# A change to a kernel

A Trainium2 kernel in raw Bass. Each change is traced through the code before it is run; then its result is given, and at the end why.

## The kernel

This version passes the check below. Parts that the changes do not touch are left out, as marked.

~~~python
from contextlib import ExitStack
import numpy as np
import concourse.bass as bass
from concourse import mybir
F32 = mybir.dt.float32
F32R = mybir.dt.float32r
ALU = mybir.AluOpType
ACT = mybir.ActivationFunctionType
BATCH, SEQ, HID = 2, 512, 512
HEADS, HEAD_DIM, STATE, GROUPS, TAPS = 128, 64, 128, 8, 4
INTER = HEADS * HEAD_DIM
P = 128
CHUNKS = SEQ // P
LATER = CHUNKS - 1
KT = HID // P
UNITS = INTER // GROUPS // P
PAIR = P // HEAD_DIM
GH = HEADS // GROUPS
HALF = UNITS // 2
ALL = GROUPS * UNITS
GROUP_TILES = 2 + 2 * UNITS
NEXT_B, NEXT_C = 12, 15
TILES = 2 + GROUPS * GROUP_TILES - 2
NORM_EPS = 1e-5
DT_MAX = 100.0
RAW, SPLIT, RING = 3, 3, 4
# ... lines 27 to 29 left out
def reached(eng, semaphore, value):
    if not isinstance(value, int) or value > 0:
        eng.wait_ge(semaphore, value)
# ... lines 33 to 47 left out
def splits_of(g, last, j):
    ahead = unit(g, last, j + 2)
# ... lines 50 to 55 left out
def build(nc, x, w_in, w_dt, conv_bc, unit_cols, dt_bias, a_log, w_out, w_dense, lora_a, lora_b, probs,
          bias, out):
    scratch = lambda name, shape: nc.dram_tensor(name, shape, F32, kind="Internal").ap()
    sums_dram = scratch("sums_dram", [BATCH * ALL, PAIR * SEQ])
# ... lines 60 to 66 stand in the diff
        sb = lambda name, shape, dt=F32: ctx.enter_context(nc.sbuf_tensor(name, shape, dt))
# ... lines 68 to 76 stand in the diff
        buffers = (sb("raw", [P, RAW, KT, P]), sb("w_high", [P, SPLIT, KT, P], F32R),
                   sb("w_low", [P, SPLIT, KT, P], F32R), tap_bc, cols, sb("bc_conv", [P, 2, BATCH, SEQ]),
                   sb("hs", [P, 2, BATCH, SEQ]), sb("scores", [P, 2, BATCH, PAIR, CHUNKS, P]),
                   sb("grown_rows", [P, BATCH, LATER, P]))
# ... lines 81 to 114 stand in the diff
        stats = sb("stats", [P, TB, 6])
        moments = sb("moments", [P, TB, 2])
        std, rstd = sb("std", [P, TB]), sb("rstd", [P, TB])
        wdt = sb("wdt", [P, KT, P])
        wdt_high, wdt_low = sb("wdt_high", [P, KT, P], F32R), sb("wdt_low", [P, KT, P], F32R)
        dtb, alog, a_neg = sb("dtb", [P, 1]), sb("alog", [P, 1]), sb("a_neg", [P, 1])
        ones, warm = sb("ones", [P, P]), sb("warm", [P, 1])
        big = lambda name: sb(name, [P, BATCH, CHUNKS * P])
# ... lines 123 to 133 stand in the diff
                             "high_ready", "low_ready"))
        (wdt_ready, a_exp_ready, a_ready, dt_product, z_ready, abs_ready, exp_ready, one_ready, log_ready,
         inverse_ready, lost_ready, ratio_ready, log1p_ready, softplus_ready, dt_ready, dta_ready,
         sums_ready, grown_ready, chunk_ready,
         decay_ready) = (
            sem(n) for n in ("wdt_ready", "a_exp_ready", "a_ready", "dt_product", "z_ready", "abs_ready", "exp_ready",
# ... lines 140 to 147 stand in the diff
            for tb in range(CHUNKS):
                sp.dma_start(xt[:, tb], x_tokens[:, tb]).then_inc(x_in[tb], 16)
            sp.dma_start(wdt[:].rearrange("p k f -> p (k f)"), w_dt).then_inc(small_in, 16)
            for tb in range(CHUNKS, TB):
                sp.dma_start(xt[:, tb], x_tokens[:, tb]).then_inc(x_in[tb], 16)
            sp.dma_start(dtb[:], dt_bias).then_inc(small_in, 16)
            sp.dma_start(alog[:], a_log).then_inc(small_in, 16)
            for t in range(RAW):
# ... lines 156 to 165 stand in the diff
                sp.wait_ge(w_low_ready, t + 1 - RAW)
                sp.dma_start(raw[:, t % RAW].rearrange("p k f -> p (k f)"), w_in[t]).then_inc(raw_in[t % RAW], 16)
            sp.dma_start(mixed[:], x_tokens).then_inc(mixed_in, 16)
            for b in range(BATCH):
                sp.wait_ge(sums_ready, b + 1)
                sp.dma_start(by_head(sums_dram)[b], sums[:, b]).then_inc(sums_stored[b], 16)
                sp.wait_ge(grown_ready, b + 1)
                sp.dma_start(by_head(grown_dram)[b], grown[:, b]).then_inc(grown_stored[b], 16)
                sp.wait_ge(chunk_ready, b + 1)
                sp.dma_start(chunk_by_head[b], chunk_decay[:, b]).then_inc(tables_stored[b], 16)
# ... lines 176 to 179 left out
            for b in range(BATCH):
                sp.wait_ge(table_ready, 3 * (b + 1))
                sp.dma_start(table_dram[b].rearrange("p g n -> p (g n)"),
                             table[:, b].rearrange("p g k n -> p (g k n)"))\
                  .then_inc(tables_stored[b], 16)
            for b in range(BATCH):
                sp.dma_start(scores[:, 1, b].rearrange("p r c l -> p (r c l)"),
                             sums_dram[b * ALL + 1].partition_broadcast(P)).then_inc(sums_in[1][b], 16)
            for b in range(BATCH):
                sp.wait_ge(grown_stored[b], 16)
                rows = grown_dram[b * ALL].rearrange("(r n) -> r n", r=PAIR)
# ... lines 191 to 203 stand in the diff
            pool.affine_select(out=ident[:], in_=ident[:], compare_op=ALU.not_equal, fill=1.0, base=0,
                               pattern=[[-1, P]], channel_multiplier=1).then_inc(ident_ready, 1)
            pool.affine_select(out=causal[:], in_=causal[:], compare_op=ALU.is_ge, fill=0.0, base=0,
                               pattern=[[1, P]], channel_multiplier=-1).then_inc(causal_ready, 1)
            for t in range(SPLIT + 2):
# ... lines 209 to 221 stand in the diff
                    pe.wait_ge(low_ready, tb + 1 - TURNS)
                for k in range(KT):
                    mm = pe.transpose(bank[tb % TURNS][:, k * P:(k + 1) * P], xn[:, tb % 2, k * P:(k + 1) * P],
                                      ident[:])
                mm.then_inc(turned, 1)
            def dt_of(b):
                pe.wait_ge(low_ready, CHUNKS * (b + 1))
                for k in range(KT):
                    pe.matmul(bank[4 + b][:], wdt_high[:, k], x_high[:, b, k], start=(k == 0), stop=False)
# ... lines 231 to 243 stand in the diff
                for k in range(KT):
                    pe.matmul(to, w_high[:, t, k], x_high[:, b, k], start=(k == 0), stop=False)
                    pe.matmul(to, w_high[:, t, k], x_low[:, b, k], start=False, stop=False)
                    mm = pe.matmul(to, w_low[:, t, k], x_high[:, b, k], start=False, stop=(k == KT - 1))
                mm.then_inc(projected, 1)
            def turn_table(i):
# ... lines 250 to 252 left out
                if i >= 2:
                    pe.wait_ge(table_ready, i - 1)
                for c in range(CHUNKS):
                    mm = pe.transpose(bank[4 + i % 2][:, c * P:(c + 1) * P], src[:, b, c * P:(c + 1) * P], ident[:])
# ... lines 257 to 266 left out
            turn_table(0)
            for b in range(BATCH):
# ... lines 269 to 277 stand in the diff
                s.wait_ge(moments_ready, tb + 1)
                s.activation(std[:, tb:tb + 1], moments[:, tb, 1:2], ACT.Sqrt, bias=eps_col[:]).then_inc(std_ready, 1)
            def high_of(tb):
                b, c = tb // CHUNKS, tb % CHUNKS
                s.wait_ge(turned, tb + 1)
                s.activation(x_high[:, b, :, c * P:(c + 1) * P],
                             bank[tb % TURNS][:].rearrange("p (k t) -> p k t", k=KT),
                             ACT.Copy).then_inc(high_ready, 1)
            def exp_of(b):
# ... lines 287 to 289 left out
                s.activation(small[:, b], small[:, b], ACT.Exp, scale=-1.0).then_inc(exp_ready, 1)
            def log_of(b):
                s.wait_ge(one_ready, b + 1)
                s.activation(logged[:, b], one_plus[:, b], ACT.Ln).then_inc(log_ready, 1)
# ... lines 294 to 300 stand in the diff
                    std_of(tb)
                if tb >= 2:
                    high_of(tb - 2)
                if tb == 4:
                    s.wait_ge(small_in, 48)
                    s.activation(wdt_high[:], wdt[:], ACT.Copy).then_inc(wdt_ready, 1)
            s.activation(a_neg[:], alog[:], ACT.Exp).then_inc(a_exp_ready, 1)
            for t in range(SPLIT):
                s.wait_ge(raw_in[t], 16)
                s.activation(w_high[:, t], raw[:, t], ACT.Copy).then_inc(w_high_ready, 1)
# ... lines 311 to 316 left out
            def bc_tap0(t, src):
                s.wait_ge(projected, BATCH * (t + 1))
                s.activation(bc_conv[:, t], src, ACT.Identity, scale=tap_bc[:, t, TAPS - 1:TAPS],
                             bias=tap_bc[:, t, TAPS:TAPS + 1]).then_inc(bc_tap0_ready, 1)
# ... lines 321 to 324 left out
            def table_of(i):
                b, kind = i // 3, i % 3
                s.wait_ge(table_turned, i + 1)
                s.activation(table[:, b, :, kind].rearrange("p g (h c) -> p c g h", c=CHUNKS),
                             bank[4 + i % 2].rearrange("p (c g h) -> p c g h", c=CHUNKS, g=2 * GROUPS),
                             ACT.Copy).then_inc(table_ready, 1)
            def growth(b):
                s.wait_ge(sums_ready, b + 1)
                s.activation(grown[:, b], sums[:, b], ACT.Exp).then_inc(grown_ready, 1)
                for c in range(CHUNKS):
                    at = slice(c * P, (c + 1) * P)
                    op = s.activation(decay[:, b, at], sums[:, b, at], ACT.Exp, bias=sums[:, b, at.stop - 1:at.stop],
                                      scale=-1.0)
                op.then_inc(decay_ready, 1)
                s.wait_ge(grown_ready, b + 1)
                s.activation(chunk_decay[:, b], grown[:, b, P - 1::P], ACT.Copy).then_inc(chunk_ready, 1)
# ... lines 341 to 349 stand in the diff
            growth(0)
# ... lines 351 to 353 left out
            s.wait_ge(cols_in[0], 16)
# ... lines 355 to 363 stand in the diff
                v.wait_ge(x_in[tb], 16)
# ... lines 365 to 368 left out
            def rstd_of(tb):
                v.wait_ge(std_ready, tb + 1)
                v.reciprocal(rstd[:, tb:tb + 1], std[:, tb:tb + 1]).then_inc(rstd_ready, 1)
# ... lines 372 to 472 left out
            for i in range(1, TAPS):
                bc_tap(i, 0, head_bank)
            for i in range(1, TAPS):
                bc_tap(i, 1, g_bank)
# ... lines 477 to 489 stand in the diff
    DT, SUMS, DECAY = range(3)
    with ExitStack() as ctx:
        sb = lambda name, shape, dt=F32: ctx.enter_context(nc.sbuf_tensor(name, shape, dt))
        sem = lambda name: ctx.enter_context(nc.semaphore(name))
# ... lines 494 to 498 left out
        y, square_sum = sb("y", [P, BATCH, SEQ]), sb("square_sum", [P, BATCH, SEQ])
        c_feat, bc = sb("c_feat", [P, BATCH, SEQ]), sb("bc", [P, BATCH, CHUNKS, P])
        acc = sb("acc", [P, TB, HID])
        grown = grown_rows
        xdecay = sb("xdecay", [P, BATCH, LATER, PAIR, HEAD_DIM])
        state = sb("state", [P, BATCH, LATER, PAIR, HEAD_DIM])
# ... lines 505 to 511 stand in the diff
                               for n in ("tables_in", "chunk_in"))
        names = ("gate_ready", "hs_ready", "turned", "xdt_ready", "xdecay_ready", "relu_ready", "exp_ready",
                 "scores_ready", "diag_done", "states_added", "state_link", "state_ready", "carried", "skip_added",
                 "carry_scaled", "y_sum", "y_ready", "y_high_ready", "y_low_ready", "squared", "square_added",
                 "out_high_ready", "out_low_ready")
# ... lines 517 to 527 stand in the diff
        xn_bank = [g_bank[:, 0], g_bank[:, 1]]
# ... lines 529 to 534 stand in the diff
                             "xt_turned", "xt_high_ready", "xt_ready",
                             "product", "biased", "result_ready", "stored2"))
        stats_link, dense_high_ready, dense_low_ready = (
            sem(n) for n in ("stats_link", "dense_high_ready", "dense_low_ready"))
# ... lines 539 to 542 left out
        def _(sp):
# ... lines 544 to 576 left out
            def body(g, last):
                for j in range(UNITS):
                    k = UNITS * g + j
                    ahead, second = unit(g, last, j + 1), unit(g, last, j + 2)
# ... lines 581 to 606 left out
                    if ahead:
                        for b in range(BATCH):
                            load_grown(ahead[2], b)
# ... lines 610 to 617 stand in the diff
            load_weight(0, place(0, 2))
# ... lines 619 to 621 left out
            for tb in range(TB):
                sp.wait_ge(ready, tb + 1)
                sp.dma_start(out_tokens[:, tb], mixed[:, tb]).then_inc(stored, 16)
            sp.wait_ge(stored, 16 * TB)
        @block.tensor
        def _(pe):
            def project(g, at, b, to):
# ... lines 629 to 631 left out
                for k in range(KT):
                    pe.matmul(to, w_high[:, slot, k], x_high[:, b, k], start=(k == 0), stop=False)
                    pe.matmul(to, w_high[:, slot, k], x_low[:, b, k], start=False, stop=False)
                    mm = pe.matmul(to, w_low[:, slot, k], x_high[:, b, k], start=False, stop=(k == KT - 1))
                mm.then_inc(projected, 1)
            def states(k, b):
                pe.wait_ge(xdecay_ready, BATCH * k + b + 1)
                for c in range(LATER):
                    mm = pe.matmul(head_bank[b][:, c * P:(c + 1) * P], b_tok[:, b, c],
                                   xdecay[:, b, c].rearrange("p r d -> p (r d)"), start=True, stop=True)
                mm.then_inc(states_added, 1)
            def diagonal(k, s, b):
# ... lines 644 to 647 left out
                for c in range(CHUNKS):
                    for r in range(PAIR):
                        mm = pe.matmul(d_bank[r * HEAD_DIM:(r + 1) * HEAD_DIM, b, c * P:(c + 1) * P],
                                       xdt[:, b, c, r], scores[:, s, b, r, c], start=True, stop=True)
                mm.then_inc(diag_done, 1)
            def carry(k, b):
                pe.wait_ge(state_ready, BATCH * k + b + 1)
                for c in range(LATER):
                    mm = pe.matmul(head_bank[b][:, c * P:(c + 1) * P], state[:, b, c].rearrange("p r d -> p (r d)"),
                                   c_feat[:, b, (c + 1) * P:(c + 2) * P], start=True, stop=True)
                mm.then_inc(carried, 1)
            def turn_hs(k, s, b):
                pe.wait_ge(hs_ready, k + 1)
                reached(pe, carry_scaled, BATCH * (k - 1) + b + 1)
                for c in range(CHUNKS):
                    mm = pe.transpose(head_bank[b][:, c * P:(c + 1) * P], hs[:, s, b, c * P:(c + 1) * P], ident[:])
                mm.then_inc(turned, 1)
            def bc_of(b, to):
                for c in range(CHUNKS):
                    at = slice(c * P, (c + 1) * P)
                    mm = pe.matmul(to[:, b, at], bc_conv[:, 0, b, at], bc_conv[:, 1, b, at], start=True, stop=True)
                mm.then_inc(bc_product, 1)
            def turn_b(b, to):
# ... lines 671 to 681 stand in the diff
                pe.matmul(out_bank[c], y_high[:, q, b, at], out_low[:, q], start=False, stop=False)
                return pe.matmul(out_bank[c], y_low[:, q, b, at], out_high[:, q], start=False, stop=(i == 1))
            def out_product(j, c):
                out_part(j, c, 0)
                out_part(j, c, 1).then_inc(out_done, 1)
            def turn_xn(tb):
# ... lines 688 to 690 left out
                for k in range(KT):
                    mm = pe.transpose(xn_bank[tb % 2][:, k * P:(k + 1) * P], xn[:, tb % 2, k * P:(k + 1) * P],
                                      ident[:])
                mm.then_inc(xt_turned, 1)
            def product_of(tb):
                to = product_bank[tb % len(product_bank)]
                pe.wait_ge(xt_ready, tb + 1)
                if tb == 0:
                    pe.wait_ge(dense_low_ready, KT)
                if tb in (2, 3):
                    pe.wait_ge(added, emptied(ALL + 1, tb - 2))
                if tb >= len(product_bank):
                    pe.wait_ge(ready, tb + 1 - len(product_bank))
                for k in range(KT):
                    high, low = xt_high[:, tb % SPLIT, k], xt_low[:, tb % SPLIT, k]
                    pe.matmul(to, high, dense_high[:, k], start=(k == 0), stop=False)
# ... lines 707 to 712 stand in the diff
                    out_product(j, c)
            def body(g, last):
                for j in range(UNITS):
                    k, s = UNITS * g + j, j % 2
                    ahead = unit(g, last, j + 1)
# ... lines 718 to 721 left out
                    if ahead:
                        pe.wait_ge(conv_ready, k + 1)
                        for b in range(BATCH):
                            reached(pe, added, emptied(k - 1, b))
                            project(ahead[0], x_at, b, x_bank[:, b])
                            if k == 0 and b == 0:
                                pe.wait_ge(b_tok_ready, 1)
                                turn_hs(0, 0, 0)
                                turn_hs(0, 0, 1)
                    if j == 0:
# ... lines 732 to 746 stand in the diff
                            pe.wait_ge(bc_ready, g + 2)
                        for b in range(BATCH):
                            project(ahead[0], x_at + 1, b, g_bank[:, b])
                    if j == 0:
                        pe.wait_ge(c_ready, g + 1)
# ... lines 752 to 762 left out
                    if j in (4, 5) and not last:
                        pe.wait_ge(gate_ready, BATCH * (k + 2))
                        for b in range(BATCH):
                            project(g, (NEXT_B, NEXT_C)[j - 4], b, g_bank[:, b])
                    if ahead:
                        for b in range(BATCH):
                            turn_hs(k + 1, (j + 1) % 2, b)
# ... lines 770 to 776 stand in the diff
                        bc_of(0, g_bank)
                        bc_of(1, g_bank)
                    if turn_over:
                        pe.wait_ge(gate_ready, BATCH * (k + 2))
                        turn_b(0, g_bank)
                        turn_b(1, g_bank)
            pe.wait_ge(bc_conv_ready, 2)
            for b in range(BATCH):
                project(0, 1, b, g_bank[:, b])
            pe.wait_ge(bc_silu, 1)
            turn_b(0, heads)
            turn_b(1, heads)
            pe.wait_ge(bc_silu, 2)
            for b in range(BATCH):
# ... lines 791 to 796 stand in the diff
                out_part(UNITS, c, 0)
            pe.wait_ge(y_low_ready, ALL)
# ... lines 799 to 805 stand in the diff
            turn_xn(0)
            turn_xn(1)
            product_of(0)
            for tb in range(2, TB):
# ... lines 810 to 813 left out
        def _(s):
# ... lines 815 to 833 left out
            def tap0(g, q, k):
# ... lines 835 to 838 left out
                s.activation(hs[:, q % 2], x_bank[:], ACT.Identity, scale=cols[:, q, TAPS - 1:TAPS],
                             bias=cols[:, q, TAPS:TAPS + 1]).then_inc(tap0_ready, 1)
            def bc_tap0(g, t):
                s.wait_ge(tap_bc_in, 16 * (g + 2))
                s.wait_ge(projected, BATCH * (tile_number(g, (NEXT_B, NEXT_C)[t]) + 1))
                s.activation(bc_conv[:, t], g_bank[:], ACT.Identity, scale=tap_bc[:, t, TAPS - 1:TAPS],
                             bias=tap_bc[:, t, TAPS:TAPS + 1]).then_inc(bc_tap0_ready, 1)
# ... lines 846 to 854 left out
            def keep_b(g, turned_b):
                s.wait_ge(b_turned, BATCH * (g + 1))
                reached(s, states_added, BATCH * UNITS * g)
                s.activation(b_tok[:].rearrange("p b c n -> p b (c n)"), turned_b[:, :, 0:LATER * P], ACT.Copy)\
                 .then_inc(b_tok_ready, 1)
            def keep_c(g):
                s.wait_ge(bc_silu, 2 * g + 2)
                reached(s, carried, BATCH * UNITS * g)
                s.activation(c_feat[:], bc_conv[:, 1], ACT.Copy).then_inc(c_ready, 1)
            def finish(g, q, k):
                s.wait_ge(y_ready, BATCH * (k + 1))
# ... lines 866 to 880 stand in the diff
                s.activation(std[:, at], moments[:, at, 1], ACT.Sqrt, bias=eps_col[:]).then_inc(ln_std_ready, 1)
            def body(g, last):
                for j in range(UNITS + 1 if last else UNITS):
                    k = UNITS * g + j
                    prev, now, ahead = (unit(g, last, j + i) for i in range(-1, 2))
                    splits = splits_of(g, last, j) if now else []
                    if now and j == 0:
# ... lines 888 to 893 stand in the diff
                        finish(*prev)
                    if now:
# ... lines 896 to 903 stand in the diff
                        high_part(*at)
                    if ahead:
                        differences(k + 1, ahead[0], ahead[1], 0)
# ... lines 907 to 915 left out
                    if ahead:
# ... lines 917 to 927 stand in the diff
            high_part(0, 3)
# ... lines 929 to 935 left out
            for b in range(BATCH):
# ... lines 937 to 943 stand in the diff
                    norm_std(tb // 2)
# ... lines 945 to 950 left out
        def _(v):
# ... lines 952 to 1029 left out
            def add_outs(g, j, cs):
                k, b = UNITS * g + j, j % 2
                for c in cs:
                    to = acc[:, CHUNKS * b + c]
                    v.wait_ge(out_done, CHUNKS * (k - 2) + c + 1)
                    if j % UNITS in (2, 3):
                        v.tensor_copy(to, out_bank[c]).then_inc(added, 1)
                    else:
                        v.wait_ge(added, emptied(k - 2, c))
                        v.tensor_tensor(to, out_bank[c], to, ALU.add).then_inc(added, 1)
            def normed_out(done, at):
# ... lines 1041 to 1056 stand in the diff
                    op = v.bn_stats(stats[:, tb], mixed[:, tb])
                op.then_inc(stats_link, 1)
# ... lines 1059 to 1079 left out
            def result(tb):
                v.wait_ge(product, tb + 1)
                v.wait_ge(biased, tb + 1)
                v.tensor_tensor(mixed[:, tb], product_bank[tb % len(product_bank)], mixed[:, tb], ALU.add).then_inc(ready, 1)
            def body(g, last):
                for j in range(UNITS):
                    k = UNITS * g + j
# ... lines 1087 to 1094 stand in the diff
                        for i in range(1, TAPS):
                            bc_tap(i, 2 * (g + 1) + j - 5, j - 5)
                    scores_here = last or j not in (5, 6)
# ... lines 1098 to 1112 left out
                    if ahead:
                        tap(1, *ahead)
                    for b in range(BATCH):
                        carried_state(*now, b)
# ... lines 1117 to 1123 stand in the diff
                        add_carry(k, b)
                    if k > 1:
                        add_outs(g, j, (0, 1))
                    if j in (4, 5) and not last:
                        for b in range(BATCH):
                            score(*ahead, b)
            keep_bc(0, d_bank)
# ... lines 1131 to 1138 stand in the diff
                    normed_out(GROUPS, tb)
            summed(0)
# ... lines 1141 to 1180 left out
        def _(pool):
# ... lines 1182 to 1234 left out
def kernel(**inputs):
# ... lines 1236 to 1249 left out
    w_in = np.stack(order)
# ... lines 1251 to 1254 left out
    unit_cols = cols.reshape(2 * GROUPS, UNITS // 2, P, -1).transpose(0, 2, 1, 3).reshape(2 * GROUPS, P, -1)
    conv_bc = np.stack([taps[nx:nx + GROUPS], taps[nx + GROUPS:]], 2).reshape(GROUPS, P, -1)
# ... lines 1257 to 1273 left out
~~~

## The check

Each version is built for the chip and then run in the instruction-level simulator with its race detector on. The run must end, and the outputs must be finite and agree with the reference within bounds. A version can fail by a data race, a semaphore race, a deadlock, NaN or inf, wrong values, a read of memory that it has not written, or a refusal by the build. The simulator fills memory that was never written with NaN and refuses most reads of bytes that still belong to an earlier tile.

## Change 1, to the kernel above

~~~diff
--- before.py
+++ after.py
@@ -60,7 +60,6 @@
     grown_dram = scratch("grown_dram", [BATCH * ALL, PAIR * SEQ])
     table_dram = scratch("table_dram", [BATCH, P, 2 * GROUPS, 3 * GH // 2 * CHUNKS])
     chunk_dram = scratch("chunk_dram", [BATCH * GROUPS, GH * CHUNKS])
-    dense_dram = scratch("dense_dram", [P, KT * HID])
     x_tokens = x.rearrange("b (c p) d -> p (b c) d", p=P)
     out_tokens = out.rearrange("b (c p) d -> p (b c) d", p=P)
     with ExitStack() as ctx:
@@ -68,9 +67,10 @@
         psum = lambda name, shape: ctx.enter_context(nc.psum_tensor(name, shape, F32))
         banks = (psum("x_bank", [P, BATCH, SEQ]), psum("g_bank", [P, BATCH, SEQ]), psum("d_bank", [P, BATCH, SEQ]),
                  psum("head_bank", [P, BATCH, SEQ]))
+        mean_col = sb("mean_col", [P, 2])
         eps_col = sb("eps_col", [P, 1])
         tap_bc, cols = sb("tap_bc", [P, 2, TAPS + 1]), sb("cols", [P, UNITS, TAPS + 3])
-        sb("to_512", [P, 10])
+        sb("to_512", [P, 8])
         x_high, x_low = sb("x_high", [P, BATCH, KT, SEQ], F32R), sb("x_low", [P, BATCH, KT, SEQ], F32R)
         mixed = sb("mixed", [P, BATCH * CHUNKS, HID])
         ident, causal = sb("ident", [P, P]), sb("causal", [P, P])
@@ -81,34 +81,31 @@
         sem = lambda name: ctx.enter_context(nc.semaphore(name))
         loads = ([sem(f"raw_in{i}") for i in range(RAW)], sem("tap_bc_in"), [sem(f"cols_in{i}") for i in range(2)],
                  [[sem(f"{n}{b}") for b in range(BATCH)] for n in ("sums_stored", "grown_stored", "tables_stored")],
-                 sem("dense_stored"), [[sem(f"sums_in{i}_{b}") for b in range(BATCH)] for i in range(2)],
+                 [[sem(f"sums_in{i}_{b}") for b in range(BATCH)] for i in range(2)],
                  [sem(f"grown_in{b}") for b in range(BATCH)])
         counts = tuple(sem(n) for n in ("w_high_ready", "w_low_ready", "projected", "bc_tap0_ready", "bc_tap_chain",
                                         "bc_conv_ready", "tap0_ready", "tap_chain", "conv_ready"))
-        prologue(nc, banks, x_high, x_low, mixed, ident, causal, eps_col, buffers, loads, counts, x_tokens,
-                 w_dt, dt_bias, a_log, w_dense, lora_a, lora_b, probs, w_in, conv_bc, unit_cols, dense_dram,
+        prologue(nc, banks, x_high, x_low, mixed, ident, causal, mean_col, eps_col, buffers, loads, counts, x_tokens,
+                 w_dt, dt_bias, a_log, w_in, conv_bc, unit_cols,
                  sums_dram, grown_dram, table_dram, chunk_dram)
-        mixer(nc, banks, x_high, x_low, mixed, ident, causal, eps_col, buffers, loads, counts, w_in,
-              conv_bc, unit_cols, w_out, bias, dense_dram, sums_dram, grown_dram, table_dram, chunk_dram,
-              out_tokens)
-def prologue(nc, banks, x_high, x_low, mixed, ident, causal, eps_col, buffers, loads, counts, x_tokens, w_dt,
-             dt_bias, a_log, w_dense, lora_a, lora_b, probs, w_in, conv_bc, unit_cols, dense_dram, sums_dram,
-             grown_dram, table_dram, chunk_dram):
+        mixer(nc, banks, x_high, x_low, mixed, ident, causal, mean_col, eps_col, buffers, loads, counts, w_in,
+              conv_bc, unit_cols, w_out, w_dense, lora_a, lora_b, probs, bias, sums_dram, grown_dram, table_dram,
+              chunk_dram, out_tokens)
+def prologue(nc, banks, x_high, x_low, mixed, ident, causal, mean_col, eps_col, buffers, loads, counts, x_tokens, w_dt,
+             dt_bias, a_log, w_in, conv_bc, unit_cols, sums_dram, grown_dram, table_dram, chunk_dram):
     raw, w_high, w_low, tap_bc, cols, bc_conv, hs, scores, grown_rows = buffers
-    raw_in, tap_bc_in, cols_in, (sums_stored, grown_stored, tables_stored), dense_stored, sums_in, grown_in = loads
+    raw_in, tap_bc_in, cols_in, (sums_stored, grown_stored, tables_stored), sums_in, grown_in = loads
     (w_high_ready, w_low_ready, projected, bc_tap0_ready, bc_tap_chain, bc_conv_ready, tap0_ready, tap_chain,
      conv_ready) = counts
     x_bank, g_bank, d_bank, head_bank = banks
     bank = [x_bank[:, 0], x_bank[:, 1], g_bank[:, 0], g_bank[:, 1], d_bank[:, 0], d_bank[:, 1]]
     TB = BATCH * CHUNKS
-    ER = lora_a.shape[0] // P
     TURNS = 4
     with ExitStack() as ctx:
         sb = lambda name, shape, dt=F32: ctx.enter_context(nc.sbuf_tensor(name, shape, dt))
         sem = lambda name: ctx.enter_context(nc.semaphore(name))
         sums, grown = sb("head_sums", [P, BATCH, CHUNKS * P]), sb("head_grown", [P, BATCH, CHUNKS * P])
         table = sb("table", [P, BATCH, 2 * GROUPS, 3, GH // 2 * CHUNKS])
-        dense = sb("dense", [P, KT, HID])
         chunk_decay = sb("chunk_decay", [P, BATCH, CHUNKS])
         xt = sb("xt", [P, TB, HID])
         xn = sb("xn", [P, 2, HID])
@@ -123,11 +120,8 @@
         z, small, one_plus, logged, inverse, lost, dt, dta, decay = (
             big(n) for n in ("z", "small", "one_plus", "logged", "inverse", "lost", "dt", "dta",
                              "decay"))
-        la, lb = sb("la", [P, ER, HID]), sb("lb", [P, ER, HID])
-        pr = sb("pr", [P, ER])
-        wd = sb("wd", [P, KT, HID])
         x_in = [sem(f"x_in{tb}") for tb in range(TB)]
-        small_in, lora_in, wd_in, mixed_in = sem("small_in"), sem("lora_in"), sem("wd_in"), sem("mixed_in")
+        small_in, mixed_in = sem("small_in"), sem("mixed_in")
         ident_ready, causal_ready = sem("ident_ready"), sem("causal_ready")
         stats_ready, moments_ready, std_ready, rstd_ready, xn_ready, turned, high_ready, low_ready = (
             sem(n) for n in ("stats_ready", "moments_ready", "std_ready", "rstd_ready", "xn_ready", "turned",
@@ -140,8 +134,7 @@
                              "one_ready", "log_ready", "inverse_ready", "lost_ready", "ratio_ready",
                              "log1p_ready", "softplus_ready", "dt_ready", "dta_ready", "sums_ready",
                              "grown_ready", "chunk_ready", "decay_ready"))
-        table_turned, table_ready, lora_ready, lora_product, lora_out, dense_ready = (
-            sem(n) for n in ("table_turned", "table_ready", "lora_ready", "lora_product", "lora_out", "dense_ready"))
+        table_turned, table_ready = sem("table_turned"), sem("table_ready")
         block = ctx.enter_context(nc.Block())
         @block.sync
         def _(sp):
@@ -156,10 +149,6 @@
                 sp.dma_start(raw[:, t].rearrange("p k f -> p (k f)"), w_in[t]).then_inc(raw_in[t], 16)
             sp.dma_start(tap_bc[:].rearrange("p t k -> p (t k)"), conv_bc[0]).then_inc(tap_bc_in, 16)
             sp.dma_start(cols[:, 0:UNITS // 2].rearrange("p q k -> p (q k)"), unit_cols[0]).then_inc(cols_in[0], 16)
-            sp.dma_start(la[:], lora_a.rearrange("(k p) d -> p k d", p=P)).then_inc(lora_in, 16)
-            sp.dma_start(lb[:], lora_b.rearrange("(k p) d -> p k d", p=P)).then_inc(lora_in, 16)
-            sp.dma_start(pr[:], probs).then_inc(lora_in, 16)
-            sp.dma_start(wd[:], w_dense.rearrange("(k p) d -> p k d", p=P)).then_inc(wd_in, 16)
             by_head = lambda t: t.rearrange("(b q) (r n) -> b (q r) n", b=BATCH, r=PAIR)
             chunk_by_head = chunk_dram.rearrange("(b g) (h c) -> b (g h) c", b=BATCH, c=CHUNKS)
             for t in range(RAW, PRELOADED):
@@ -191,13 +180,12 @@
                 for r in range(PAIR):
                     sp.dma_start(grown_rows[r * HEAD_DIM:(r + 1) * HEAD_DIM, b].rearrange("p c l -> p (c l)"),
                                  rows[r, P:].partition_broadcast(HEAD_DIM)).then_inc(grown_in[b], 16)
-            sp.wait_ge(dense_ready, KT)
-            sp.dma_start(dense_dram, dense[:].rearrange("p k d -> p (k d)")).then_inc(dense_stored, 16)
             sp.wait_ge(mixed_in, 16)
         @block.gpsimd
         def _(pool):
             pool.memset(ident[:], 0.0).then_inc(ident_ready, 1)
             pool.memset(causal[:], 1.0).then_inc(ident_ready, 1)
+            pool.memset(mean_col[:], 1.0 / (INTER // GROUPS)).then_inc(ident_ready, 1)
             pool.memset(eps_col[:], NORM_EPS).then_inc(ident_ready, 1)
             pool.memset(ones[:], 1.0).then_inc(ident_ready, 1)
             pool.wait_ge(ident_ready, 2)
@@ -209,13 +197,9 @@
                 pool.wait_ge(w_high_ready, t + 1)
                 pool.tensor_tensor(w_low[:, t % SPLIT], raw[:, t % RAW], w_high[:, t % SPLIT].bitcast(F32), ALU.subtract)\
                     .then_inc(w_low_ready, 1)
-            pool.wait_ge(wd_in, 16)
-            for k in range(KT):
-                pool.wait_ge(lora_out, k + 1)
-                pool.tensor_tensor(dense[:, k], dense[:, k], wd[:, k], ALU.add).then_inc(dense_ready, 1)
         @block.tensor
         def _(pe):
-            pe.wait_ge(ident_ready, 5)
+            pe.wait_ge(ident_ready, 6)
             def turn_x(tb):
                 pe.wait_ge(xn_ready, tb + 1)
                 if tb >= TURNS:
@@ -231,13 +215,6 @@
                     pe.matmul(bank[4 + b][:], wdt_high[:, k], x_low[:, b, k], start=False, stop=False)
                     mm = pe.matmul(bank[4 + b][:], wdt_low[:, k], x_high[:, b, k], start=False, stop=(k == KT - 1))
                 mm.then_inc(dt_product, 1)
-            def lora(k):
-                pe.wait_ge(bc_conv_ready, 1)
-                reached(pe, lora_out, k - 1)
-                for r in range(ER):
-                    mm = pe.matmul(head_bank[:, k % 2], la[:, r, k * P:(k + 1) * P], lb[:, r], start=(r == 0),
-                                   stop=(r == ER - 1))
-                mm.then_inc(lora_product, 1)
             def project(t, b):
                 to = (head_bank, g_bank, x_bank)[t][:, b]
                 pe.wait_ge(w_low_ready, t + 1)
@@ -269,9 +246,6 @@
                 project(2, b)
             for i in range(1, 6):
                 turn_table(i)
-            pe.wait_ge(lora_ready, ER)
-            for k in range(KT):
-                lora(k)
         @block.scalar
         def _(s):
             def std_of(tb):
@@ -294,7 +268,7 @@
             def inverse_of(b):
                 s.wait_ge(log_ready, b + 1)
                 s.activation(inverse[:, b], logged[:, b], ACT.Exp, scale=-1.0).then_inc(inverse_ready, 1)
-            s.wait_ge(ident_ready, 5)
+            s.wait_ge(ident_ready, 6)
             s.activation(warm[:], eps_col[:], ACT.Sqrt)
             for tb in range(TB + 2):
                 if tb < TB:
@@ -341,9 +315,6 @@
             s.wait_ge(tap_bc_in, 16)
             bc_tap0(0, head_bank[:])
             high_part(3)
-            s.wait_ge(lora_in, 48)
-            for r in range(ER):
-                s.activation(lb[:, r], lb[:, r], ACT.Copy, scale=pr[:, r:r + 1]).then_inc(lora_ready, 1)
             bc_tap0(1, g_bank[:])
             high_part(4)
             table_of(0)
@@ -355,9 +326,6 @@
             s.wait_ge(projected, BATCH * 3)
             s.activation(hs[:, 0], x_bank[:], ACT.Identity, scale=cols[:, 0, TAPS - 1:TAPS],
                          bias=cols[:, 0, TAPS:TAPS + 1]).then_inc(tap0_ready, 1)
-            for k in range(KT):
-                s.wait_ge(lora_product, k + 1)
-                s.activation(dense[:, k], head_bank[:, k % 2], ACT.Copy).then_inc(lora_out, 1)
         @block.vector
         def _(v):
             def stats_of(tb):
@@ -477,13 +445,14 @@
             for i in range(1, TAPS):
                 tap(i)
             v.wait_ge(causal_ready, 1)
-def mixer(nc, banks, x_high, x_low, mixed, ident, causal, eps_col, buffers, loads, counts, w_in, conv_bc,
-          unit_cols, w_out, bias, dense_dram, sums_dram, grown_dram, table_dram, chunk_dram, out_tokens):
+def mixer(nc, banks, x_high, x_low, mixed, ident, causal, mean_col, eps_col, buffers, loads, counts, w_in, conv_bc,
+          unit_cols, w_out, w_dense, lora_a, lora_b, probs, bias, sums_dram, grown_dram, table_dram, chunk_dram,
+          out_tokens):
     x_bank, g_bank, d_bank, heads = banks
     out_bank = [x_bank[:, 0], x_bank[:, 1], d_bank[:, 0], d_bank[:, 1]]
     head_bank = [heads[:, 0], heads[:, 1]]
     raw, w_high, w_low, tap_bc, cols, bc_conv, hs, scores, grown_rows = buffers
-    raw_in, tap_bc_in, cols_in, (sums_stored, grown_stored, tables_stored), dense_stored, sums_in, grown_in = loads
+    raw_in, tap_bc_in, cols_in, (sums_stored, grown_stored, tables_stored), sums_in, grown_in = loads
     (w_high_ready, w_low_ready, projected, bc_tap0_ready, bc_tap_chain, bc_conv_ready, tap0_ready, tap_chain,
      conv_ready) = counts
     TB = BATCH * CHUNKS
@@ -505,7 +474,7 @@
         b_tok = sb("b_tok", [P, BATCH, LATER, STATE])
         tables = sb("tables", [P, BATCH, 2, 3, GH // 2, CHUNKS])
         chunk_tab = sb("chunk_tab", [P, BATCH, GH, CHUNKS])
-        g_std, g_rstd, squares = sb("g_std", [P, TB]), sb("g_rstd", [P, TB]), sb("squares", [P, TB])
+        g_std, g_rstd = sb("g_std", [P, TB]), sb("g_rstd", [P, TB])
         d_col, norm_col = cols[:, :, TAPS + 1], cols[:, :, TAPS + 2]
         out_raw_in = [sem(f"out_raw_in{i}") for i in range(2)]
         tables_in, chunk_in = ([[sem(f"{n}{b}_{h}") for h in range(2)] for b in range(BATCH)]
@@ -517,11 +486,15 @@
         (gate_ready, hs_ready, turned, xdt_ready, xdecay_ready, relu_ready, exp_ready, scores_ready, diag_done,
          states_added, state_link, state_ready, carried, skip_added, carry_scaled, y_sum, y_ready, y_high_ready,
          y_low_ready, squared, square_added, out_high_ready, out_low_ready) = (sem(n) for n in names)
-        (bc_silu, b_turned, b_tok_ready, bc_product, bc_ready, c_ready, squares_turned, var_done, std_ready, rstd_ready, out_done,
+        (bc_silu, b_turned, b_tok_ready, bc_product, bc_ready, c_ready, var_done, std_ready, rstd_ready, out_done,
          added, mixed_ready) = (
-            sem(n) for n in ("bc_silu", "b_turned", "b_tok_ready", "bc_product", "bc_ready", "c_ready", "squares_turned", "var_done",
+            sem(n) for n in ("bc_silu", "b_turned", "b_tok_ready", "bc_product", "bc_ready", "c_ready", "var_done",
                              "std_ready", "rstd_ready", "out_done", "added", "mixed_ready"))
-        dense, dense_high, dense_low = x_high[:, 0].bitcast(F32), x_low[:, 0], x_high[:, 0]
+        ER = lora_a.shape[0] // P
+        la, lb = bc_conv[:, 1], raw[:, 0:ER].rearrange("p r k f -> p r (k f)")
+        dense = scores[:, 0].rearrange("p b r c l -> p (b r) (c l)")
+        dense_high, dense_low = x_low[:, 0], x_high[:, 0]
+        pr = sb("pr", [P, ER])
         bias_row = bc_conv[:, 0, 0]
         xn = hs[:, 0]
         xt_high, xt_low = w_high, w_low
@@ -529,6 +502,8 @@
         product_bank = [heads[:, 0], heads[:, 1], x_bank[:, 0], x_bank[:, 1]]
         stats, moments = sb("stats2", [P, TB, 6]), sb("moments2", [P, TB, 2])
         std, rstd = sb("std2", [P, TB]), sb("rstd2", [P, TB])
+        la_in, lb_in, lb_ready, lora_product, dense_ready = (
+            sem(n) for n in ("la_in", "lb_in", "lb_ready", "lora_product", "dense_ready"))
         (dense_in, bias_in, mean_ready, ln_std_ready, ln_rstd_ready, xn_ready, xt_turned, xt_high_ready, xt_ready,
          product, biased, ready, stored) = (
             sem(n) for n in ("dense_in", "bias_in", "mean_ready", "ln_std_ready", "ln_rstd_ready", "xn_ready2",
@@ -610,8 +585,13 @@
                     if last and j == UNITS - 1:
                         sp.wait_ge(b_turned, BATCH * GROUPS)
                         sp.dma_start(bias_row, bias.partition_broadcast(P)).then_inc(bias_in, 16)
-                        sp.wait_ge(projected, BATCH * TILES)
-                        sp.dma_start(dense.rearrange("p k d -> p (k d)"), dense_dram).then_inc(dense_in, 16)
+                        sp.wait_ge(c_ready, GROUPS)
+                        sp.dma_start(la, lora_a.rearrange("(k p) d -> p k d", p=P)).then_inc(la_in, 16)
+                        sp.dma_start(pr[:], probs).then_inc(lb_in, 16)
+                        sp.wait_ge(w_low_ready, TILES)
+                        sp.dma_start(lb, lora_b.rearrange("(k p) d -> p k d", p=P)).then_inc(lb_in, 16)
+                        sp.wait_ge(diag_done, BATCH * (ALL - 1))
+                        sp.dma_start(dense, w_dense.rearrange("(k p) d -> p k d", p=P)).then_inc(dense_in, 16)
             for b in range(BATCH):
                 sp.wait_ge(tables_stored[b], TABLE_STORES)
                 load_tables(0, b, 0)
@@ -671,11 +651,12 @@
                 for c in range(LATER):
                     mm = pe.transpose(to[:, b, c * P:(c + 1) * P], bc_conv[:, 0, b, c * P:(c + 1) * P], ident[:])
                 mm.then_inc(b_turned, 1)
-            def turn_squares():
+            def var_of():
                 for tb in range(TB):
                     b, at = tb // CHUNKS, slice(tb % CHUNKS * P, (tb % CHUNKS + 1) * P)
-                    mm = pe.transpose(g_bank[:, b, at], square_sum[:, b, at], ident[:])
-                mm.then_inc(squares_turned, 1)
+                    mm = pe.matmul(g_bank[:, 0, 2 * tb:2 * tb + 2], square_sum[:, b, at], mean_col[:], start=True,
+                                   stop=True)
+                mm.then_inc(var_done, 1)
             def out_part(j, c, i):
                 b, q, at = j % 2, flushed(j)[i], slice(c * P, (c + 1) * P)
                 pe.matmul(out_bank[c], y_high[:, q, b, at], out_high[:, q], start=(i == 0), stop=False)
@@ -707,6 +688,14 @@
                     pe.matmul(to, high, dense_low[:, k], start=False, stop=False)
                     mm = pe.matmul(to, low, dense_high[:, k], start=False, stop=(k == KT - 1))
                 mm.then_inc(product, 1)
+            def lora(k):
+                pe.wait_ge(lb_ready, ER)
+                pe.wait_ge(la_in, 16)
+                reached(pe, dense_ready, k - 1)
+                for r in range(ER):
+                    mm = pe.matmul(g_bank[:, k % 2], la[:, r, k * P:(k + 1) * P], lb[:, r], start=(r == 0),
+                                   stop=(r == ER - 1))
+                mm.then_inc(lora_product, 1)
             def later_outs(j, k):
                 pe.wait_ge(skip_added, k + 1)
                 for c in (2, 3):
@@ -732,15 +721,20 @@
                         pe.wait_ge(b_tok_ready, g + 1)
                     for b in range(BATCH):
                         states(k, b)
+                    if not ahead:
+                        pe.wait_ge(gate_ready, BATCH * ALL)
+                        lora(0)
                     for b in range(BATCH):
                         reached(pe, added, emptied(k - 1, 2 + b))
                         diagonal(k, s, b)
+                    if not ahead:
+                        lora(1)
                     if ahead:
                         pe.wait_ge(gate_ready, BATCH * (k + 1))
                         if j == 0:
                             pe.wait_ge(b_tok_ready, g + 1)
                         if j == 1:
-                            reached(pe, var_done, g)
+                            reached(pe, std_ready, g)
                         if j in (5, 6) and not last:
                             pe.wait_ge(bc_conv_ready, 2 * (g + 1) + j - 4)
                         if turn_over:
@@ -770,7 +764,7 @@
                     if j == 0 and g > 0:
                         pe.wait_ge(square_added, (UNITS - 1) * g)
                         pe.wait_ge(gate_ready, BATCH * (k + 2))
-                        turn_squares()
+                        var_of()
                     if j == UNITS - 2 and not last:
                         pe.wait_ge(bc_silu, 2 * (g + 2))
                         pe.wait_ge(gate_ready, BATCH * (k + 2))
@@ -791,6 +785,8 @@
                 bc_of(b, d_bank)
             over_groups(pe, body)
             later_outs(UNITS - 1, ALL - 1)
+            lora(2)
+            lora(3)
             pe.wait_ge(out_low_ready, ALL)
             for c in range(CHUNKS):
                 pe.wait_ge(added, emptied(ALL - 1, c))
@@ -799,7 +795,8 @@
             for c in range(CHUNKS):
                 out_part(UNITS, c, 1).then_inc(out_done, 1)
             pe.wait_ge(square_added, (UNITS - 1) * GROUPS)
-            turn_squares()
+            pe.wait_ge(dense_ready, KT)
+            var_of()
             for c in range(CHUNKS):
                 pe.wait_ge(added, emptied(ALL, c))
                 out_product(UNITS + 1, c)
@@ -866,15 +863,17 @@
                 reached(s, out_done, CHUNKS * (k - 2))
                 s.activation(y_high[:, q % RING], y[:], ACT.Copy, scale=norm_col[:, q:q + 1]).then_inc(y_high_ready, 1)
                 if q == 0:
-                    reached(s, squares_turned, g)
+                    reached(s, var_done, g)
                     s.activation(square_sum[:], y[:], ACT.Square).then_inc(squared, 1)
                 else:
                     s.activation(gate[:, q % 2], y[:], ACT.Square).then_inc(squared, 1)
+            def dense_part(i):
+                s.wait_ge(dense_ready, i + 1)
+                s.activation(dense_high[:, i], dense[:, i], ACT.Copy).then_inc(dense_high_ready, 1)
             def group_std(done):
                 s.wait_ge(var_done, done)
                 reached(s, rstd_ready, done - 1)
-                s.activation(g_std[:], squares[:], ACT.Sqrt, bias=eps_col[:], scale=1.0 / (INTER // GROUPS))\
-                 .then_inc(std_ready, 1)
+                s.activation(g_std[:], g_bank[:, 0, 0:2 * TB:2], ACT.Sqrt, bias=eps_col[:]).then_inc(std_ready, 1)
             def norm_std(pair):
                 s.wait_ge(mean_ready, pair + 1)
                 at = slice(2 * pair, 2 * pair + 2)
@@ -888,6 +887,8 @@
                         if g > 0:
                             keep_b(g, g_bank)
                         keep_c(g)
+                    if j == 1 and g > 0:
+                        group_std(g)
                     if j in (5, 6) and not last:
                         bc_tap0(g, j - 5)
                     if prev:
@@ -896,8 +897,6 @@
                         s.wait_ge(out_raw_in[j % 2], 16 * (HALF * g + j // 2 + 1))
                         reached(s, out_done, CHUNKS * (k - 2))
                         s.activation(out_high[:, j % RING], out_raw[:, j % 2], ACT.Copy).then_inc(out_high_ready, 1)
-                    if j == 1 and g > 0:
-                        group_std(g)
                     if ahead:
                         tap0(*ahead)
                     for at in splits[:2]:
@@ -917,11 +916,15 @@
                         differences(k + 1, ahead[0], ahead[1], 1)
                         decays(k + 1, ahead[1], 1)
                     if j == UNITS:
+                        for i in range(2, KT):
+                            dense_part(i)
                         group_std(GROUPS)
                     if last and j == UNITS - 1:
-                        s.wait_ge(dense_in, 16)
-                        for i in range(KT):
-                            s.activation(dense_high[:, i], dense[:, i], ACT.Copy).then_inc(dense_high_ready, 1)
+                        s.wait_ge(lb_in, 32)
+                        for r in range(ER):
+                            s.activation(lb[:, r], lb[:, r], ACT.Copy, scale=pr[:, r:r + 1]).then_inc(lb_ready, 1)
+                        for i in range(2):
+                            dense_part(i)
             silu_bc(0, 0)
             silu_bc(0, 1)
             silu_hs(0, 0)
@@ -937,7 +940,6 @@
                 s.wait_ge(sums_stored[b], 16)
                 s.wait_ge(grown_stored[b], 16)
                 s.wait_ge(tables_stored[b], TABLE_STORES)
-            s.wait_ge(dense_stored, 16)
             over_groups(s, body)
             for tb in range(TB):
                 if tb % 2 == 0:
@@ -1041,16 +1043,15 @@
                 v.wait_ge(added, emptied(UNITS * done + at // CHUNKS, at % CHUNKS))
                 v.scalar_tensor_tensor(out=mixed[:, at], in0=acc[:, at], scalar=g_rstd[:, at:at + 1],
                                        in1=mixed[:, at], op0=ALU.mult, op1=ALU.add).then_inc(mixed_ready, 1)
-            def squares_of(done):
-                v.wait_ge(squares_turned, done)
-                reached(v, std_ready, done - 1)
-                v.tensor_reduce(squares[:], g_bank[:].rearrange("p b (c l) -> p (b c) l", c=CHUNKS),
-                                mybir.AxisListType.X, ALU.add).then_inc(var_done, 1)
             def group_rstd(done):
                 v.wait_ge(std_ready, done)
                 reached(v, mixed_ready, TB * (done - 1))
                 v.reciprocal(g_rstd[:], g_std[:]).then_inc(rstd_ready, 1)
                 v.wait_ge(rstd_ready, done)
+            def dense_of(k):
+                v.wait_ge(dense_in, 16)
+                v.wait_ge(lora_product, k + 1)
+                v.tensor_tensor(dense[:, k], g_bank[:, k % 2], dense[:, k], ALU.add).then_inc(dense_ready, 1)
             def norm_stats(pair):
                 v.wait_ge(mixed_ready, TB * (GROUPS - 1) + 2 * (pair + 1))
                 for tb in (2 * pair, 2 * pair + 1):
@@ -1087,8 +1088,6 @@
                     prev, now, ahead = (unit(g, last, j + i) for i in range(-1, 2))
                     for b in range(BATCH):
                         to_heads(g, j, k, b)
-                    if j == 1 and g > 0:
-                        squares_of(g)
                     if k > 2:
                         add_outs(g, j - 1, (2,))
                     if j in (5, 6) and not last:
@@ -1117,7 +1116,11 @@
                     if ahead:
                         tap(2, *ahead)
                         tap(3, *ahead)
+                    if last and j == UNITS - 1:
+                        dense_of(0)
                     skip(j, k)
+                    if last and j == UNITS - 1:
+                        dense_of(1)
                     for b in range(BATCH):
                         carry_part(k, b)
                     for b in range(BATCH):
@@ -1131,8 +1134,9 @@
             over_groups(v, body)
             y_low_part(UNITS - 1, ALL - 1)
             add_outs(GROUPS - 1, UNITS - 1, (2, 3))
+            dense_of(2)
+            dense_of(3)
             add_outs(GROUPS - 1, UNITS, range(CHUNKS))
-            squares_of(GROUPS)
             group_rstd(GROUPS)
             def summed(pair):
                 for tb in (2 * pair, 2 * pair + 1):
~~~

### Trace

1. The hunks, in the diff's order.
 - `build`: drops `dense_dram` and `dense_stored`, adds `mean_col` [P, 2], and shrinks `to_512` from 10 to 8 floats.
 - Prologue: drops `dense`, `la`, `lb`, `pr`, `wd`, four loads, the store, Pool's adds, PE `lora`, and ScalarE's scaling and evacuation. Adds a `mean_col` memset. PE and ScalarE now wait for `ident_ready` 6.
 - Mixer names: `squares` and `squares_turned` go. `la` = `bc_conv[:, 1]`, `lb` = `raw[:, 0:ER]`, `dense` = `scores[:, 0]`, plus a new `pr` and five semaphores.
 - SP: four loads in the last unit.
 - PE: `var_of` replaces `turn_squares`, `lora(0..3)` is added, and the j == 1 wait moves to `std_ready`.
 - ScalarE: `dense_part`, `group_std` read from PSUM and placed earlier, and `lb` scaling.
 - VectorE: `squares_of` goes and `dense_of(0..3)` comes.

2. Space and constants. `mean_col` takes 8 bytes and `to_512` gives back 8. In the mixer `squares` gives back 32 bytes, and `pr` takes 4·ER. The prologue shrinks. `ident_ready` now gets five memset increments plus the `ident` select, which is 6. `pool.wait_ge(ident_ready, 2)` still covers the first two memsets, `ident` and `causal`. The later memsets touch other tiles. PE's wait for 6 precedes any mixer use of `mean_col`.

3. Is `var_of` the same arithmetic? The stationary operand is `square_sum[:, b, at]` (128 features by 128 tokens) and the moving operand is `mean_col` [P, 2] of 1/1024. The output [token, 2] is the sum over partitions scaled by 1/1024, twice. The old path transposed, reduced over features and scaled by 1/1024, giving the same number. Outputs for tb = 0, 3, 7 are columns 0:2, 6:8 and 14:16 of `g_bank[:, 0]`. `g_bank[:, 0, 0:2 * TB:2]` picks columns 0, 2, ..., 14, so 8 values for `g_std` [P, 8]. Each matmul has `start=True` in one bank. The Trainium skill's PSUM page says this clears bits, not data, and every group is a single matmul, so earlier columns survive.

4. Is `g_bank` ordered around that read? Group g, unit 0: PE waits for `gate_ready` 2(k+2), writes, and increments `var_done`. ScalarE waits for `var_done` g and reads. PE's next use is in unit 1, behind `reached(pe, std_ready, g)`. The final one: `xn` must come from `mixed`, which needs `g_rstd`, which needs `std_ready` 8; the waits of `turn_xn` itself are left out. `square_sum` is rewritten in `finish` q = 0 after `var_done` g, so its readers are finished.

5. Does the earlier `group_std(g)` block a producer of `var_done`? It now stands before `finish` of unit 0 in ScalarE's j = 1. PE needs `square_added` 7g, whose last term follows `finish` of unit 7, in ScalarE's j = 0. The old `squares_of(g)` stood near the top of VectorE's j = 1, so VectorE had no later work feeding `square_added`. PE's gate for k+1 is also ScalarE j = 0 work, as the PE wait inside body k shows. The chain runs forward. Pool's lines are left out.

6. Shapes and aliases. `bc_conv[:, 1]` is [P, 2, 512]. The load of `lora_a` as [P, ER, 512] fits for ER = 2, and `raw[:, 0:2]` becomes [P, 2, 512]. The host shapes are left out. `scores[:, 0]` is [P, 2·2, 4·128] = [P, 4, 512], matching KT = 4.

7. Are old readers finished?
 - `la`: SP waits for `b_turned` 16, which PE gives after the last `bc_of`. The Trainium skill's TensorE page says matmuls complete in program order. SP then waits for `c_ready` 8, after ScalarE's `keep_c(7)`. Both readers of `bc_conv[:, 1]` are covered.
 - `lb`: `w_low_ready` 144 = TILES. The old wait `projected, BATCH * TILES` shows the tile count is reached, and each low part is the later read of its `raw` slot.
 - `dense`: unit 63 has s = 1 and unit 62 has s = 0. `diag_done` 126 = 2·63 covers units 0 to 62, so slot 0 is finished with.
 - `lb_in` gets 16 + 16 and is waited at 32, the full total, as the DMA page requires.

8. Are `x_low[:, 0]` and `x_high[:, 0]` free without the old SP wait for `projected`? `dense_part(0)` waits for `dense_ready` 1, set by `dense_of(0)` after `lora_product` 1, set by PE matmuls queued after every `project` (the last is in unit 62). `dense_low` uses `x_high[:, 0]`; the lines writing it are left out. `dense` no longer shares those bytes.

9. Do `lora` and `dense_of` keep banks apart? `lora(0)` takes bank 0 after `gate_ready` 128, so the last gate read is finished. `lora(1)` takes bank 1. `lora(2)` waits for `dense_ready` 1 and `lora(3)` for 2, so each bank is emptied first. The final `var_of` waits for `dense_ready` 4 before bank 0 is overwritten. `dense_of` has one PSUM and one SBUF input, legal on VectorE. `lb` scaling reads SBUF in place and PE waits for `lb_ready` ER.

10. Can unit 63 lock up? PE stands in `lora(0)` until ScalarE reaches the end of its j = 7. Before that ScalarE does `finish(62)`, needing `y_ready` 126 from Pool's body 62, and `out_high`, needing `out_done` 4·61 = 244. Increments 243 and 244 are the c = 2, 3 products of `later_outs` for unit 62. Is that call before `lora(0)`? `diagonal` in body 63 follows `reached(pe, added, emptied(k - 1, 2 + b))`, which needs those products issued earlier, and no such call is printed between `states` and that wait. So they precede. `splits` is empty because `unit(g, last, 9)` does not exist. ScalarE lines 907 to 915 are left out.

11. VectorE in the same unit: `carried_state` needs `states`, issued before `lora(0)`. `dense_of(0)` then waits for `lora_product` 1 and `dense_in`; the load's waits, `diag_done` 126 the last of them, need nothing of unit 63. `lora(1)` follows `diagonal(63)`, needing `added` for banks 2 and 3 of the previous unit. `skip` reads diagonal results, so those adds stand before it, as in the old order. The adds for bank 3 are not printed; no printed line puts them after `dense_of(0)`. `dense_of(1)` closes behind `lora(1)`.

12. The tail. ScalarE j = 8: `finish(63)`, `dense_part(2)`, `dense_part(3)`, `group_std(8)`. VectorE: `y_low_part`, `add_outs` (2, 3), `dense_of(2)`, `dense_of(3)`, last adds. PE: `later_outs`, `lora(2)`, `lora(3)`, then the out parts. `dense_of(2)` needs only `y_high` and PE work queued before `lora(2)`; `dense_part(2)` needs `dense_of(2)`. `var_of` comes after all four. No cycle. `product_of(0)` waits for `dense_low_ready` 4, much later. Pool's place for `dense_low` is left out; a hold there for parts 2 and 3 would be released by `lora`, which does not wait for `square_added`.

13. Removed waits: prologue stores of `dense` are gone with `s.wait_ge(dense_stored, 16)`, and nothing printed still reads `dense_dram`. Prologue `head_bank` loses one user and its waits together.

14. Weighing: no data, count, shape or value fault stands on the printed lines. The riskiest new access is `lora(0)` blocking PE mid-unit while ScalarE finishes j = 7. It closes by the `added` wait before `diagonal`, which forces `later_outs` ahead of it. The remaining doubt is a cycle through the left-out ScalarE or Pool lines. The forecast is a pass.

Verdict before the run: it passes the check (chance of passing: 80 in 100).

### Result

The version passed the check. It also gave the right result on a Trainium2 chip.

## Why change 1 passed

A near version failed with a data race:

~~~text
PsumBankConflict: PSUM bank conflict (core 0): PE WRITE(g_bank) and the earlier DVE READ(g_bank) both use PSUM bank 2, partitions 0-31, and nothing orders them: the earlier instruction is DVE instruction #1908 and engine PE is only synchronized with DVE instructions through #1907.
Prior Instruction I-18760 : DVE TensorTensor wait:S[lora_product]>=3 out=[dt.float32@scores_set+1024:[[4096, 128], [1, 512]]] in=[dt.float32@g_bank_set:[[1024, 128], [1, 512]], dt.float32@scores_set+1024:[[4096, 128], [1, 512]]] op=AluOpType.add  update:S[dense_ready]++1
[cut]
~~~

From that version to this one:

~~~diff
--- before.py
+++ after.py
@@ -796,4 +796,5 @@
                 out_part(UNITS, c, 1).then_inc(out_done, 1)
             pe.wait_ge(square_added, (UNITS - 1) * GROUPS)
+            pe.wait_ge(dense_ready, KT)
             var_of()
             for c in range(CHUNKS):
~~~

The easiest break is the final `var_of()`'s reuse of `g_bank[:, 0]`. `lora(2)` writes that bank, and VectorE's `dense_of(2)` reads it once `lora_product` reaches 3. PE meanwhile issues output products and then `var_of()`, whose first matmul writes `g_bank[:, 0, 0:2]`.

The earlier PE waits do not cover that read. `square_added` counts other work. `added` at `emptied(ALL - 1, c)` likely reaches only the adds that VectorE issues just before `dense_of(2)`, which fits the message: PE is synchronized with DVE only through #1907, and the unordered read is #1908, a TensorTensor waiting `S[lora_product]>=3`. The message does not print the PE instruction; it is likely `var_of`'s first write.

The one differing line, `pe.wait_ge(dense_ready, KT)`, makes PE wait for all four `dense_of` completions, the third being this read. It cannot lock: `lora(2)` and `lora(3)` are queued before it, and VectorE issues `dense_of(2)` and `dense_of(3)` before `add_outs(GROUPS - 1, UNITS, range(CHUNKS))`.

The deciding rule comes from the message: a PE write and a DVE read of one bank and partitions must be ordered. The Trainium skill's PSUM page also calls such an overlap a collision. How the near version behaves on a chip: not run.

The trace in hindsight. The forecast was right. Step 9 closed the deciding risk: "The final `var_of` waits for `dense_ready` 4 before bank 0 is overwritten." Step 14 ranked `lora(0)` as riskiest, but the near run broke at the reuse after `lora(2)`.

Step 12 is false in "`dense_of(2)` needs only `y_high` and PE work queued before `lora(2)`": its wait is `lora_product` at 3, which `lora(2)` itself supplies. The order still has no cycle.

Step 10's "`splits` is empty" rested on left-out lines of `splits_of`, and step 11's place for the bank 3 adds was inferred. The pass settles the doubt over a cycle through left-out ScalarE or Pool lines, for this version.

To carry over. When new matmuls borrow a PSUM bank near the end of a kernel, check that the next PE write to that bank stands behind a wait that covers the last borrowed read, directly or through a chain, and that the writes feeding that read are queued before the wait.
